# A change to a kernel

A Trainium2 kernel in raw Bass. Each change is traced through the code before it is run; then its result is given, and at the end why.

## The inputs

From the reference program:

~~~python
kernel_name = 'mk_decoder_preln_d1_seqx_r4_9ad3fe'
~~~

The reference program's inputs, by name, type and shape:

~~~text
x: float32 [16, 128, 256]
ctx_1024: float32 [16, 128, 256]
L0_attn_latent_w: float32 [256, 72]
L0_attn_latent_b: float32 [72]
L0_attn_Wd_w: float32 [16, 256, 72]
L0_attn_Wd_b: float32 [16, 72]
L0_attn_out_w: float32 [1152, 256]
L0_attn_out_b: float32 [256]
L0_xattn_w: float32 [1, 1, 256]
L0_xattn_u: float32 [1, 1, 256]
L0_ffn_router_w: float32 [8, 256]
L0_ffn_w_gate: float32 [8, 512, 256]
L0_ffn_w_up: float32 [8, 512, 256]
L0_ffn_w_down: float32 [8, 256, 512]
~~~

## The kernel

This version passes the check below. Parts that the changes do not touch are left out, as marked.

~~~python
import numpy as np
import concourse.bass as bass
from concourse import mybir
from contextlib import ExitStack
B, T, C = 16, 128, 256
H, L = 16, 72
NE, F = 8, 512
GB = 4
NG = B // GB
NU = NG * 16
EPS = 1e-5
TN = B * T
# ... lines 13 to 15 left out
PHASES = [-(-(2 * n - NE * (TW - 1)) // TW) for n in (TN * 3 // 4, TN * 7 // 8)] + [NT]
NX = 4
SHARE, SHARE_TILES = 0.9, 4.0
# ... lines 19 to 28 stand in the diff
    order = []
    def emit(*step):
        order.append(step)
# ... lines 32 to 42 left out
    def own(it, *locks):
        while any(st[k] for k in locks):
            yield -1
        for k in locks:
            st[k] = True
        r = yield from it
        for k in locks:
            st[k] = False
        return r
# ... lines 52 to 60 left out
    def ln1_stats(g):
        yield from stats(1, g, 0, GB)
        ln1.add(g)
# ... lines 64 to 99 left out
    def stage_a(g):
        yield from own(a_norm(g), "norm")
        yield from a_kv(g)
# ... lines 103 to 190 left out
    def plan(i):
        emit("p1", i)
        yield 2.0
        emit("p2", i)
        planned.add(i)
        yield 2.0
    def stage_e(g, b0, nb):
        while g + b0 // 2 > 0 and g + b0 // 2 - 1 not in xd:
            yield -1
        yield from own(e_ln2(g, b0, nb), "norm")
        yield
        yield from e_sig(g, b0, nb)
        yield from rest(5)
        emit("out", g, b0, nb)
# ... lines 205 to 219 stand in the diff
            now[0] += 1
            credit[0] = min(credit[0] + st["share"], st["share"] + 0.1)
            for i, parts_ in enumerate(beside):
                while credit[0] > 0 and parts_ and parts_[0][0] <= n and wake[i] <= now[0]:
                    c = next(parts_[0][1], "end")
                    if c == "end":
                        parts_.pop(0)
                    elif c is not None and c < 0:
                        wake[i] = now[0] - c
                    else:
                        credit[0] -= c or 0.6
    def finish(n, until):
        st["rush"] = True
        while not until():
            assert any(p and p[0][0] <= n for p in beside)
            for i, parts_ in enumerate(beside):
                if parts_ and parts_[0][0] <= n and next(parts_[0][1], "end") == "end":
                    parts_.pop(0)
# ... lines 238 to 251 stand in the diff
            if phase(j) in planned:
# ... lines 253 to 274 stand in the diff
        if 2 <= n < NU + 2:
            emit("Y", n - 2)
        turn(n, 2)
        if n == NU:
# ... lines 279 to 288 left out
    st.update(quick=True, pace=PACE_TILES, share=SHARE_TILES, gap=GAP_TILES)
    fetched = [3]
# ... lines 291 to 297 stand in the diff
            emit("ltk", fetched[0])
# ... lines 299 to 307 left out
    split_w(0, 1)
# ... lines 309 to 315 stand in the diff
        beside_turn(j + 3)
# ... lines 317 to 335 left out
    def wait_ge(self, sem, value):
        if value > self.met.get(id(sem), 0):
            self.met[id(sem)] = value
            self.eng.wait_ge(sem, value)
def build(nc, x, ctxin, lw, lb, wd, wdb, ow, ob, xw, xu, rw, wf, out, xs, xd):
# ... lines 341 to 346 left out
    ORDER = schedule()
# ... lines 348 to 353 left out
    def nth(*s):
        return place[s]
    def before(name, at):
        return sum(s[0] == name for s in ORDER[:at])
    ctx = ExitStack()
    with ctx:
        def sb(name, shape, dt=fp32, stack=ctx):
            return stack.enter_context(nc.sbuf_tensor(name, shape, dt))
        def sem(name):
            return ctx.enter_context(nc.semaphore(name))
        X = sb("X", [128, B, C])
# ... lines 365 to 367 left out
        arena = sb("arena", [128, 3072])
# ... lines 369 to 375 left out
        SL = sb("SL", [128, NG, 2, GB], i32)
# ... lines 377 to 402 stand in the diff
        xnTs = [xnTa, xnTb]
        WF = [sb(f"WF{i}", [128, 2, 3072], f32r) for i in range(2)]
        WR = [arena, sb("WR1", [128, 3072])]
# ... lines 406 to 410 left out
        Y = [sb(f"Y{i}", [128, 2, C]) for i in range(2)]
        P = [ctx.enter_context(nc.psum_tensor(f"P{i}", [128, 512], fp32)) for i in range(6)]
        PO = ctx.enter_context(nc.psum_tensor("PO", [128, 2, 512], fp32))
        QB, SB, PTB, YB, TR = P[0], [P[1], P[2]], P[3], P[4], P[5]
        GP, UP, TG = [P[0], P[1]], [P[2], P[3]], P[4]
        off = [0]
        def piece(n):
            off[0] += n
            return small[:, off[0] - n:off[0]]
# ... lines 420 to 426 left out
        rs2 = piece(4)
        nr = piece(4)
        mr = piece(4)
        NM = [piece(4) for _ in range(2)]
# ... lines 431 to 437 stand in the diff
        rwf = piece(16)
        rt = piece(14 * 32).rearrange("p (n b e) -> p n b e", n=14, e=NE)
        io = piece(32).rearrange("p (b e) -> p b e", e=NE)
        ios = piece(32).rearrange("p (b e) -> p b e", e=NE)
        obf = piece(256)
        RUN = piece(NE)
        ecap = piece(NE)
        jio = piece(NT)
        big = piece(NT * NE).rearrange("p (j e) -> p j e", e=NE)
        big2 = piece(NT * NE).rearrange("p (j e) -> p j e", e=NE)
# ... lines 448 to 455 stand in the diff
        pad = EX[:, 3, 0:144].rearrange("p (a c) -> p a c", c=2)
# ... lines 457 to 470 left out
        s_x = [sem(f"x_loaded{g}") for g in range(NG)]
        s_small, s_wd, s_ow, s_ctx = sem("small_loaded"), sem("wd_loaded"), sem("ow_loaded"), sem("ctx_loaded")
        s_fill = sem("padding_filled")
        s_cpool, s_cact, s_cdve = sem("pool_constants"), sem("act_constants"), sem("dve_constants")
        s_zero, s_d0, s_padset, s_rowset = sem("arena_zeroed"), sem("d0_filled"), sem("padding_set"), sem("zero_row_set")
        s_vown, s_gown = sem("dve_own"), sem("pool_own")
# ... lines 477 to 488 stand in the diff
        s_nr, s_sig, s_ex, s_x2p, s_x2d = sem("half_rstd"), sem("gate"), sem("gated"), sem("x2_by_pool"), sem("x2_by_dve")
        s_lg, s_lgc, s_r2, s_rexp, s_rank, s_run, s_slot, s_wgt = (sem(n) for n in (
            "logits", "logits_copied", "choices", "gate_exps", "ranks", "run_counts", "slots", "weights"))
        s_pe_, s_pr = sem("plan_experts"), sem("plan_rows")
        s_xd = [sem(f"xd_stored{i}") for i in range(5)]
        s_sc = [sem(f"slots_scattered{i}") for i in range(5)]
        s_out = [sem(f"x2_stored{i}") for i in range(5)]
        s_tk = [sem(f"tokens_loaded{i}") for i in range(4)]
        s_wf = [[sem(f"w_loaded{i}_{k}") for k in range(3)] for i in range(2)]
        s_xg = [sem(f"rows_gathered{i}") for i in range(NX)]
        s_whi, s_wlo = [sem(f"w_hi{k}") for k in range(3)], [sem(f"w_lo{k}") for k in range(3)]
        s_tg, s_gthi, s_gtlo = sem("rows_transposed"), sem("gt_hi"), sem("gt_lo")
        s_up, s_silu, s_h, s_hrhi, s_hrlo = sem("gate_up"), sem("silu"), sem("hidden"), sem("hr_hi"), sem("hr_lo")
        s_dn, s_y, s_acc = sem("down"), sem("y_ready"), sem("y_added")
        POOLC = {n: i + 1 for i, n in enumerate(("ident", "mask", "iota", "ut", "ones"))}
        IDX = len(POOLC) + NG + 2
        ACTC = {n: i + 1 for i, n in enumerate(("lw", "identr", "mask", "ut", "onem", "onr", "ob", "ew", "eu", "wd"))}
        DVEC = {n: i + 1 for i, n in enumerate(("lw", "ob", "wdb", "ios", "ecap", "jio", "run", "wd"))}
# ... lines 507 to 514 stand in the diff
            name, a = s[0], s[1:]
            if name in ("tx", "kt", "w1", "wb", "r3") or (name == "va" and a[1] == 0) or (name == "lg" and a[3] == 0):
                tr_free[s] = last
            if name == "tx":
                last = (s_txlo if a[0] == 1 else s_xt3, xt_count(*s))
# ... lines 520 to 526 stand in the diff
                last = (s_wk, nth(*s))
            elif name == "lgc":
# ... lines 529 to 537 stand in the diff
                x2_at[a[0], a[2]] = (s_x2d if a[3] else s_x2p, x2_count[who])
            elif name == "nmb":
                xn_free[a[0], a[1], a[2]] = last_xn
# ... lines 541 to 563 stand in the diff
            for k in range(2):
                e.dma_start(xs.rearrange("(a p r) c -> a p (r c)", a=2, p=128)[k], EX[:, 3, 0:144]).then_inc(s_fill, 16)
# ... lines 566 to 577 stand in the diff
                lo, hi = GB * g + b0, GB * g + b0 + nb
                e.dma_start(ov[:, lo:hi, :], X[:, lo:hi, :]).then_inc(s_out[g + b0 // 2], 16)
            def store_xn(g, b0, nb):
                sp.wait_ge(s_xn, 2 * nth("xn", 3, g, b0, nb - 2))
                r0 = T * (GB * g + b0)
                e.dma_start(xd[r0:r0 + T * nb, :].rearrange("(b t) c -> t b c", t=T), XN[:, b0:b0 + nb, :]).then_inc(s_xd[g + b0 // 2], 16)
            def load_w(j, k):
# ... lines 585 to 591 stand in the diff
                    sp.wait_ge(s_wsum, 5 * total["wa"])
                if j > 1:
                    sp.wait_ge(s_whi[k], j - 1)
                    sp.wait_ge(s_wlo[k], j - 1)
                v = e.value_load(PI[0:1, j:j + 1], min_val=0, max_val=NE - 1)
                e.dma_start(WR[i][:, a:b], wf[bass.ds(v, 1), :, a:b].rearrange("a p n -> (a p) n")).then_inc(s_wf[i][k], 16)
            def load_tk(j):
                sp.wait_ge(s_pr, phase(j) + 1)
                for i in range(3 + phase(j)):
                    sp.wait_ge(s_sc[i], SCATTERS[i])
                sp.wait_ge(s_fill, 48)
                if j > 3:
                    sp.wait_ge(s_tk[j % 4], 16 * (j // 4))
                v = e.value_load(PI[0:1, NT + j:NT + j + 1], min_val=0, max_val=NE * CAP - TW)
                e.dma_start(TK[:, j, :, :], xs[bass.ds(v, TW), :].rearrange("(p a) c -> p a c", a=2)).then_inc(s_tk[j % 4], 16)
# ... lines 607 to 612 stand in the diff
                    store_xn(*a)
# ... lines 614 to 617 left out
            sp.wait_ge(s_acc, 32 * NT)
            for i in range(5):
                sp.wait_ge(s_sc[i], SCATTERS[i])
                sp.wait_ge(s_out[i], 16)
                sp.wait_ge(s_xd[i], 16)
        def tensor_program(e):
            pe = Waits(e)
            def mm3(o, lt, rt_, start, stop, skip=False):
                for n, (a, b) in enumerate(((0, 0), (0, 1), (1, 0))):
                    r = e.matmul(o, lt(a), rt_(b), start=start and n == 0, stop=stop and n == 2, skip_group_check=skip)
                return r
# ... lines 629 to 638 left out
            def keys(g):
                xnT = xnTs[g % 2]
                pe.wait_ge(s_txlo, xt_count("tx", 1, g, 0, GB, 1))
                pe.wait_ge(s_cact, ACTC["lw"])
                pe.wait_ge(s_cdve, DVEC["lw"])
                tr_wait("kt", g)
                for k in range(2):
                    p = mm3(TR[0:L, :], lambda a: Lw[:, a, k, :], lambda a: xnT[:, a, k, :], k == 0, k == 1)
                p.then_inc(s_kt, 1)
            def values(g, h):
                xnT = xnTs[g % 2]
                if h == 0:
                    tr_wait("va", g, h)
                for b in (2 * h, 2 * h + 1):
                    for k in range(2):
# ... lines 654 to 713 stand in the diff
                tr_wait("w1", g, k)
                for b in range(GB):
                    p = e.transpose(TR[:, 128 * b:128 * b + 128], CX[:, b, 128 * k:128 * k + 128], ident[:, :])
# ... lines 717 to 731 left out
            def ranks(g, b0, nb):
# ... lines 733 to 736 left out
                for b in range(1, nb + 1):
                    for b_ in range(b):
                        z = b == nb and b_ == b - 1
                        p = e.matmul(TR[:, NE * b:NE * b + NE], onem[:, :], Mr[:, b_, :], start=False, stop=z, skip_group_check=True)
                p.then_inc(s_rank, 1)
            def transpose_rows(j):
                pe.wait_ge(s_xg[j % NX], 32 * (j // NX + 1))
# ... lines 744 to 750 stand in the diff
                p.then_inc(s_tg, 1)
            def gate_up(j, n):
# ... lines 753 to 755 left out
                u = 2 * j + n
# ... lines 757 to 763 stand in the diff
                    pe.wait_ge(s_wlo[k0], j + 1)
# ... lines 765 to 769 left out
            def down(j):
                dn = WF[j % 2][:, :, 2048:3072].rearrange("p a (f d) -> p a f d", f=4)
                O = PO[:, j % 2, :]
# ... lines 773 to 775 left out
                if j < 2:
                    pe.wait_ge(s_add, total["add"])
# ... lines 778 to 812 left out
        def scalar_program(e):
# ... lines 814 to 830 left out
            def normalise(kind, g, b0, q):
# ... lines 832 to 839 left out
                else:
                    ac.wait_ge(s_cact, ACTC["onr"])
                for b in (q, q + 1):
                    e.activation(XN[:, b0 + b, :], X[:, GB * g + b0 + b, :], ACT.Identity, bias=nm[:, b:b + 1], scale=mvy[:, b:b + 1]).then_inc(s_xn, 1)
            def xt_hi(kind, g, b0, nb, k):
                c = slice(128 * b0, 128 * (b0 + nb))
                ac.wait_ge(s_tx, nth("tx", kind, g, b0, nb, k))
                if kind == 1:
                    if g >= 2:
                        ac.wait_ge(s_q, q_upto(g - 2))
# ... lines 850 to 897 stand in the diff
                ac.wait_ge(s_d0, 1)
# ... lines 899 to 902 left out
            def ctx_cur(g, k):
                ac.wait_ge(s_wexp, nth("w2", g, k))
                ac.wait_ge(s_cact, ACTC["eu"])
                e.activation(cuv, epv, ACT.Copy, scale=xus[:, k:k + 1]).then_inc(s_wcu, 1)
            def ctx_cur_v(g, k):
                ac.wait_ge(s_evv, nth("w4", g, k))
                e.activation(cwv, evv, ACT.Copy, scale=xus[:, k:k + 1]).then_inc(s_wcw, 1)
            def wkv_out(g, k):
                ac.wait_ge(s_wb, nth("wb", g, k))
                ac.wait_ge(s_fill, 48)
                if g >= 2:
                    ac.wait_ge(s_ex, nth(*[s for s in ORDER if s[0] == "x2" and s[1] == g - 2][-1]))
                e.activation(WK[g % 2][:, :, 128 * k:128 * k + 128], trv, ACT.Copy, scale=0.5).then_inc(s_wk, 1)
            def gate(g, b0, b):
# ... lines 917 to 922 left out
                for b_ in (b, b + 1):
                    e.activation(EX[:, b_, :], X[:, GB * g + b_, :], ACT.Tanh, bias=mr[:, b_ - b0:b_ - b0 + 1], scale=nr[:, b_ - b0:b_ - b0 + 1]).then_inc(s_sig, 1)
# ... lines 925 to 929 left out
            def w_hi(j, k):
# ... lines 931 to 937 stand in the diff
                    ac.wait_ge(s_up, 4 * (j - 1))
                e.activation(WF[i][:, 0, a:b], WR[i][:, a:b], ACT.Copy).then_inc(s_whi[k], 1)
            def rows_hi(j):
                ac.wait_ge(s_tg, j + 1)
                ac.wait_ge(s_up, 4 * (j - 1))
                e.activation(GT[j % 2][:, 0, :, :], TG[:, :].rearrange("p (k t) -> p k t", k=2), ACT.Copy).then_inc(s_gthi, 1)
# ... lines 944 to 948 left out
            def hidden_hi(j, n):
                ac.wait_ge(s_h, 2 * j + n + 1)
                ac.wait_ge(s_dn, j - 1)
                e.activation(HR[j % 2][:, 0, 2 * n:2 * n + 2, :], HF[n][:, :].rearrange("p (f t) -> p f t", f=2), ACT.Copy).then_inc(s_hrhi, 1)
            def weigh(j):
# ... lines 954 to 957 left out
                for a_ in range(2):
                    e.activation(Y[j % 2][:, a_, :], PO[:, j % 2, C * a_:C * a_ + C], ACT.Copy, scale=TK[:, j, a_, 1:2]).then_inc(s_y, 1)
            for name, *a in ORDER:
                if name == "xn":
                    normalise(*a)
                elif name == "tx":
# ... lines 964 to 981 stand in the diff
# ... lines 982 to 1000 left out
        def rsqrt(e, done, v, y, n, finish):
# ... lines 1002 to 1010 left out
            r.then_inc(finish, 1)
        def vector_program(e):
            ve_ = Waits(e)
            own = [0]
# ... lines 1015 to 1020 left out
            def sub_lo(o, src, hi):
                return e.tensor_tensor(o, src, hi.bitcast(fp32), ALU.subtract)
            ve_.wait_ge(s_small, N_SMALL)
            ve_.wait_ge(s_cact, ACTC["lw"])
# ... lines 1025 to 1031 stand in the diff
            e.tensor_copy(ecap, pl[:, 0, :].bitcast(i32)).then_inc(s_cdve, 1)
# ... lines 1033 to 1046 stand in the diff
                    e.bn_stats(st[:, b, :], X[:, GB * g + b0 + b, :]).then_inc(s_bn, 1)
            def aggregate(kind, g, b0, nb, quick):
# ... lines 1049 to 1051 left out
                if kind > 1:
                    ve_.wait_ge(s_xn, 2 * before("xn", ORDER.index(("agg", kind, g, b0, nb, quick))))
# ... lines 1054 to 1063 left out
            def shift(kind, g, b0, nb):
                mv, y = (mv1[:, GB * g:GB * g + GB, :], rs1[:, GB * g:GB * g + GB]) if kind == 1 else (mv2, rs2)
                ve_.wait_ge(s_rstd, agg_count(kind, g, b0, nb))
                ve_.wait_ge(s_xn, 2 * before("xn", ORDER.index(("nmb", kind, g, b0, nb))))
                e.scalar_tensor_tensor(out=nm[:, 0:nb], in0=mv[:, 0:nb, 0], scalar=-1.0, in1=y[:, 0:nb], op0=ALU.mult, op1=ALU.mult).then_inc(s_nmb, 1)
            def xt_lo(kind, g, b0, nb, k):
                if kind == 1:
                    c = slice(128 * b0, 128 * (b0 + nb))
# ... lines 1072 to 1087 stand in the diff
                e.tensor_reduce(NM[n % 2], SB[n % 2][:, :].rearrange("p (h s) -> p h s", h=4), AX.X, ALU.max, negate=True).then_inc(s_max, 1)
# ... lines 1089 to 1104 stand in the diff
            def scan(g, k, i, n):
# ... lines 1106 to 1190 left out
            def plan_views(i):
                j0 = PHASES[i - 1] if i else 0
                n = PHASES[i] - j0
                nf, tl, te, one, first, m, v = (pl[0:1, i, :] for i in range(1, 8))
                eid, rs, un, tmp = (pj[0:1, i, 0:n] for i in range(1, 5))
                return j0, n, nf, tl, te, one, first, m, v, eid, rs, un, tmp
            def plan_counts(i):
                j0, n, nf, tl, te, one, first, m, v, eid, rs, un, tmp = plan_views(i)
# ... lines 1199 to 1209 left out
            def plan_tiles(i):
                j0, n, nf, tl, te, one, first, m, v, eid, rs, un, tmp = plan_views(i)
# ... lines 1212 to 1245 left out
            def hidden(j, n):
# ... lines 1247 to 1250 left out
                e.tensor_tensor(HF[n][:, :], SG[n][:, :], UP[n][:, :], ALU.mult).then_inc(s_h, 1)
            def hidden_lo(j, n):
                r = HR[j % 2][:, :, 2 * n:2 * n + 2, :]
                ve_.wait_ge(s_hrhi, 2 * j + n + 1)
                sub_lo(r[:, 1], HF[n][:, :].rearrange("p (f t) -> p f t", f=2), r[:, 0]).then_inc(s_hrlo, 1)
            for s in ORDER:
# ... lines 1257 to 1262 left out
                    shift(*a)
# ... lines 1264 to 1280 stand in the diff
                    ctx_kv(*a)
# ... lines 1282 to 1309 left out
        def gpsimd_program(e):
            po = Waits(e)
            own = [0]
# ... lines 1313 to 1443 left out
        def _(eng):
            sync_program(eng)
        @block.tensor
        def _(eng):
            tensor_program(eng)
        @block.vector
        def _(eng):
            vector_program(eng)
        @block.scalar
        def _(eng):
            scalar_program(eng)
        @block.gpsimd
        def _(eng):
            gpsimd_program(eng)
def _lay(inputs):
    g = {k: np.asarray(v) for k, v in inputs.items()}
    wg = g["L0_ffn_w_gate"].transpose(0, 2, 1).reshape(NE, 2, 128, F).transpose(0, 2, 1, 3).reshape(NE, 128, 2 * F)
    wu = g["L0_ffn_w_up"].transpose(0, 2, 1).reshape(NE, 2, 128, F).transpose(0, 2, 1, 3).reshape(NE, 128, 2 * F)
    wn = g["L0_ffn_w_down"].transpose(0, 2, 1).reshape(NE, 4, 128, C).transpose(0, 2, 1, 3).reshape(NE, 128, 4 * C)
    a = {
# ... lines 1464 to 1472 stand in the diff
        "rw": g["L0_ffn_router_w"].T.reshape(2, 128, NE).transpose(1, 0, 2).reshape(128, 2 * NE),
# ... lines 1474 to 1488 left out
~~~

## The check

Each version is built for the chip and then run in the instruction-level simulator with its race detector on. The run must end, and the outputs must be finite and agree with the reference within bounds. A version can fail by a data race, a semaphore race, a deadlock, NaN or inf, wrong values, a read of memory that it has not written, or a refusal by the build. The simulator fills memory that was never written with NaN and refuses most reads of bytes that still belong to an earlier tile. The race detector takes semaphore waits and drains, with what follows from them, as order. Queue order serves between TensorE's matmuls and transposes, except in the row-tile case below; on another engine it does not order a compute instruction's write after an earlier compute instruction's read, whatever the distance. It also counts as data races, when nothing orders them, two engines on one PSUM bank and 32-partition quadrant, reads included; two matmuls from different row tiles of one tiling mode into one bank and quadrant; and two Pool instructions in which different Q7 cores both read or both write the same 16 partitions, the cores being counted from each operand's start partition. A wait on an engine's compute instruction covers its earlier compute instructions. Most reads of SBUF or PSUM bytes last written under another tensor's name are refused, padding included.

## Change 1, to the kernel above

~~~diff
--- before.py
+++ after.py
@@ -19,10 +19,14 @@
 GAP, GAP_TILES = 5, 3
 PACE, PACE_TILES = 1.0, 0.1
 SCANS_FROM = 5
-BLOCKS = ([(g, hq, 0, GB) for g in range(3) for hq in range(4)]
-          + [(g, hq, b0, 2) for g in range(3, NG) for b0 in (0, 2) for hq in range(4)])
-UNITS = [(k, g, hq, b0 + b) for k, (g, hq, b0, nb) in enumerate(BLOCKS) for b in range(nb)]
-LAST_UNIT = {k: n for n, (k, *_) in enumerate(UNITS)}
+NQ = L // 8
+NB = 2
+NK = B // NB
+UNITS = [(b // NB, b, hq) for b in range(B) for hq in range(4)]
+PER = 4 * NB
+PARTS_O = ((0, 3), (3, 5), (5, 7), (7, 9))
+def last_of(g):
+    return 4 * GB * (g + 1)
 def phase(j):
     return sum(j >= z for z in PHASES)
 def schedule():
@@ -205,15 +209,13 @@
         yield from own(e_ln3(g, b0, nb), "norm")
         yield from own(e_route(g, b0, nb), "route")
     def first():
-        for h in range(4):
-            emit("ow", h)
-            yield
         emit("ctx", 0)
+        yield
         ctx_in.append(0)
-    beside = [[(0, first()), (0, stage_a(1)), (0, own(ln1_stats(2), "norm")), (0, own(ln1_stats(3), "norm")), (19, stage_a(2)), (35, stage_a(3))],
-              [(19, stage_e(0, 0, GB)), (35, stage_e(1, 0, GB)),
-               (51, stage_e(2, 0, GB)), (51, plan(0)), (59, stage_e(3, 0, 2))],
-              [(NU + 3, stage_e(3, 2, 2))],
+    beside = [[(0, first()), (0, stage_a(1)), (0, own(ln1_stats(2), "norm")), (0, own(ln1_stats(3), "norm")), (18, stage_a(2)), (34, stage_a(3))],
+              [(23, stage_e(0, 0, GB)), (39, stage_e(1, 0, GB)),
+               (55, stage_e(2, 0, GB)), (55, plan(0)), (61, stage_e(3, 0, 2))],
+              [(NU + 4, stage_e(3, 2, 2))],
               [(SCANS_FROM, both_w(0)), (SCANS_FROM, both_w(1)), (1, both_w(2)), (1, both_w(3))]]
     def turn(n, k=1):
         for _ in range(k):
@@ -238,14 +240,21 @@
         st["rush"] = False
     for _ in stage_a(0):
         pass
-    for j in range(4):
-        emit("q", 0, j, j % 2)
+    for m in range(NQ):
+        emit("q", 0, m)
     st.update(rush=False, quick=False)
-    q_steps = {}
-    for k in range(1, len(BLOCKS)):
-        a, b = max(0, LAST_UNIT.get(k - 2, 0)), LAST_UNIT[k - 1] - 1
-        for m, j in enumerate(range(0, 4, GB // BLOCKS[k][3])):
-            q_steps.setdefault(min(b, a + m), []).append((k, j))
+    q_steps, o_steps = {}, {}
+    for k in range(1, NK):
+        for m in range(NQ):
+            q_steps.setdefault(PER * (k - 1) + (2 * m) // 3, []).append((k, m))
+    for b in range(B):
+        for i in range(4):
+            o_steps.setdefault(4 * b + 7 + (i if b < 12 else i // 2 if b < B - 1 else 0), []).append((b, i))
+    def projections(n):
+        for b, i in o_steps.get(n, ()):
+            emit("O", b, i)
+            if i == 3 and b % 2:
+                emit("add", b // 2)
     waiting, loaded = [], [False]
     def load_w(j, k):
         if j < NT:
@@ -253,22 +262,18 @@
                 emit("lw", j, k)
             else:
                 waiting.append((j, k))
-    for n in range(NU + 3):
+    for n in range(NU + 4):
         if 2 <= n < NU + 2:
             emit("T", n - 2)
         if n < NU:
             emit("S", n)
         turn(n)
         for job in q_steps.get(n, ())[:1]:
-            emit("q", *job, 0)
+            emit("q", *job)
         turn(n)
-        if n >= 3:
-            emit("O", n - 3)
-            k = UNITS[n - 3][0]
-            if UNITS[n - 3][2] == 3 and n - 3 == LAST_UNIT[k]:
-                emit("add", BLOCKS[k][0], BLOCKS[k][2], BLOCKS[k][3])
+        projections(n)
         for job in q_steps.get(n, ())[1:]:
-            emit("q", *job, 0)
+            emit("q", *job)
         turn(n)
         if n < NU:
             emit("N", n)
@@ -291,7 +296,7 @@
     def ready(j):
         return phase(j) in planned
     def beside_turn(upto):
-        turn(NU + 3)
+        turn(NU + 4)
         while waiting and ready(waiting[0][0]):
             load_w(*waiting.pop(0))
         while fetched[0] <= min(upto, NT - 1) and ready(fetched[0]):
@@ -309,7 +314,7 @@
     emit("tg", 0)
     for j in range(NT):
         if j + 1 < NT and not ready(j + 1):
-            finish(NU + 3, lambda: ready(j + 1))
+            finish(NU + 4, lambda: ready(j + 1))
         beside_turn(j + 3)
         split_w(j + 1, 0)
         emit("up", j, 0)
@@ -377,26 +382,24 @@
         PI = sb("PI", [1, 2 * NT], i32)
         TKS = sb("TKS", [128, NG, 2, GB, 2])
         TK = sb("TK", [128, NT, 2, 2])
-        with ExitStack() as s0:
-            raw = sb("raw", [L, H * C], fp32, s0)
         cxa = sb("cxa", [128, 2048])
         CX = cxa[:, 0:1024].rearrange("p (b c) -> p b c", b=GB)
         XT3 = sb("XT3", [128, 2, 512])
-        sb("rest_of_raw", [128, 1024])
         s1 = ExitStack()
         xnTa = sb("xnTa", [128, 2, 2, 512], f32r, s1)
-        Wd = sb("Wd", [128, 2, 2, H, L], f32r, s1)
+        Wd = sb("Wd", [128, 2, 2, NQ, 128], f32r, s1)
         KT = [sb(f"KT{i}", [L, 512], fp32, s1) for i in range(2)]
-        V = [sb(f"V{i}", [128, 2, GB, L], f32r, s1) for i in range(2)]
-        Vf = sb("Vf", [128, GB, L], fp32, s1)
-        qT = [sb(f"qT{i}", [L, 4, 512], fp32, s1) for i in range(2)]
-        Ow = sb("Ow", [L, 2, H, C], f32r, s1)
+        V = [sb(f"V{i}", [128, GB, L], fp32, s1) for i in range(2)]
+        qP = sb("qP", [128, NQ, 128 * NB], fp32, s1)
+        qT = [sb(f"qT{i}", [L, H, 128 * NB], fp32, s1) for i in range(2)]
+        Ow = sb("Ow", [128, NQ, C], fp32, s1)
         Lw = sb("Lw", [128, 2, 2, L], f32r, s1)
         obr = sb("obr", [1, 2, C], f32r, s1)
         onr = sb("onr", [1, 128], f32r, s1)
         EB = [sb(f"EB{i}", [128, 4, 128], fp32, s1) for i in range(2)]
-        PT = sb("PT", [128, 2, 512], f32r, s1)
-        ZT = sb("ZT", [L, 2, 512], f32r, s1)
+        PT = [sb(f"PT{i}", [128, 512], fp32, s1) for i in range(2)]
+        ZT = [sb(f"ZT{i}", [L, 4, 128], fp32, s1) for i in range(2)]
+        zP = [sb(f"zP{i}", [128, NQ, 128], fp32, s1) for i in range(3)]
         maskr = sb("maskr", [128, 4, 128], f32r, s1)
         identr = sb("identr", [128, 128], f32r, s1)
         s1.close()
@@ -431,7 +434,7 @@
         SM = [piece(4) for _ in range(2)]
         lbc = piece(1)
         lbb = piece(L)
-        wdb_s = piece(H)
+        wdb_s = piece(NQ)
         xws = piece(2)
         xus = piece(2)
         ew = piece(2)
@@ -448,8 +451,7 @@
         pl = piece(16 * NE).rearrange("p (n e) -> p n e", e=NE)
         pj = piece(8 * NT).rearrange("p (n j) -> p n j", j=NT)
         assert off[0] <= 1794
-        rWd = arena[:, 0:2304].rearrange("p (k h l) -> p k h l", k=2, h=H)
-        rOw = raw[:, :].rearrange("p (h c) -> p h c", h=H)
+        rWd = arena[:, 0:2304].rearrange("p (k m r) -> p k m r", k=2, m=NQ)
         rLw = arena[:, 2304:2304 + 2 * L].rearrange("p (k l) -> p k l", k=2)
         mf = EX[:, 0:2, :].rearrange("p a (b s) -> p (a b) s", s=128)
         ut_f = EX[:, 2, 0:128]
@@ -477,12 +479,13 @@
         s_bn, s_ve, s_rstd, s_nmb, s_xn = sem("bn_done"), sem("var_ready"), sem("rstd_ready"), sem("shift_ready"), sem("xn_ready")
         s_tx, s_txhi, s_txlo, s_xt3 = sem("xn_transposed"), sem("xt_hi"), sem("xt_lo"), sem("xt3_ready")
         s_kt, s_kth = sem("keys"), sem("keys_ready")
-        s_va, s_vf, s_vhi, s_vlo = sem("values"), sem("values_biased"), sem("values_hi"), sem("values_lo")
-        s_owhi, s_owlo = sem("ow_hi"), sem("ow_lo")
-        s_q, s_qt = sem("queries"), sem("queries_ready")
+        s_va, s_v = sem("values"), sem("values_ready")
+        s_q, s_qp = sem("queries"), sem("queries_biased")
+        s_qd = [sem(f"queries_by_head{i}") for i in range(2)]
         s_S, s_max, s_exp, s_rcp, s_prob = sem("scores"), sem("row_max"), sem("exps"), sem("row_rcp"), sem("probs")
-        s_T, s_pthi, s_ptlo = sem("probs_transposed"), sem("pt_hi"), sem("pt_lo")
-        s_Y, s_zthi, s_ztlo = sem("mixed"), sem("zt_hi"), sem("zt_lo")
+        s_T, s_pt = sem("probs_transposed"), sem("pt_ready")
+        s_Y, s_z = sem("mixed"), sem("zt_ready")
+        s_zd = [sem(f"z_packed{i}") for i in range(2)]
         s_O, s_add = sem("projected"), sem("x1_added")
         s_w1, s_wexp, s_evv, s_wcu, s_wcw = sem("ctx_transposed"), sem("ek"), sem("ekv"), sem("cur_k"), sem("cur_kv")
         s_scan, s_wsum, s_wrcp, s_wb, s_wk = sem("scans"), sem("wkv_sums"), sem("wkv_rcp"), sem("wkv_transposed"), sem("wkv_ready")
@@ -507,8 +510,7 @@
         N_SMALL = 8 * 16
         tr_free, last = {}, None
         xn_free, last_xn = {}, None
-        bn_count, sig_before, heads = {}, {}, {}
-        q_heads = 0
+        sig_before = {}
         x2_count = {"p": 0, "d": 0}
         x2_at = {}
         for at, s in enumerate(ORDER):
@@ -520,7 +522,7 @@
             elif name == "kt":
                 last = (s_kth, nth(*s))
             elif name == "vb":
-                last = (s_vf, nth(*s))
+                last = (s_v, nth(*s))
             elif name == "w1":
                 last = (s_evv, nth(*s))
             elif name == "wb":
@@ -529,9 +531,6 @@
                 last = (s_lgc, nth(*s))
             elif name == "r3":
                 last = (s_run, nth(*s))
-            elif name == "q":
-                q_heads += GB // BLOCKS[a[0]][3]
-                heads[s] = q_heads
             elif name == "x2":
                 who = "d" if a[3] else "p"
                 x2_count[who] += 1
@@ -541,23 +540,19 @@
                 last_xn = a
             elif name == "nr":
                 sig_before[s] = before("sig", at)
-        def q_done(k):
-            return max(v for s, v in heads.items() if s[1] == k)
-        def last_of(g):
-            return 1 + max(n for n, u in enumerate(UNITS) if u[1] == g)
         def q_upto(g):
-            return max(nth(*s) for s in heads if BLOCKS[s[1]][0] == g)
+            return max(nth(*s) for s in ORDER if s[0] == "q" and s[1] // 2 == g)
         def sync_program(e):
             sp = Waits(e)
             x_load = lambda g: e.dma_start(X[:, GB * g:GB * g + GB, :], xv[:, GB * g:GB * g + GB, :]).then_inc(s_x[g], 16)
             x_load(0)
             for dst, src in ((lbc[0:L, :], lb.rearrange("(l a) -> l a", a=1)),
                              (lbb, lb.rearrange("(a l) -> a l", a=1).broadcast_to([128, L])),
-                             (wdb_s[0:L, :], wdb), (xws, xw), (xus, xu), (rwf, rw),
+                             (wdb_s, wdb), (xws, xw), (xus, xu), (rwf, rw),
                              (obf[0:1, :], ob.rearrange("(a c) -> a c", a=1)), (rLw, lw)):
                 e.dma_start(dst, src).then_inc(s_small, 16)
             e.dma_start(rWd, wd).then_inc(s_wd, 16)
-            e.dma_start(rOw, ow).then_inc(s_ow, 16)
+            e.dma_start(Ow[:, :, :], ow).then_inc(s_ow, 16)
             for g in range(1, NG):
                 x_load(g)
             sp.wait_ge(s_padset, 2)
@@ -566,12 +561,22 @@
             sp.wait_ge(s_rowset, 1)
             e.dma_start(xd[TN:TN + 1, :], WK[0][0:1, 0, :]).then_inc(s_fill, 16)
             def load_ctx(g):
-                if g == 0:
-                    sp.wait_ge(s_owhi, 4)
-                    sp.wait_ge(s_owlo, 4)
-                else:
+                if g:
                     sp.wait_ge(s_w1, nth("w1", g - 1, 1))
                 e.dma_start(CX, cv[:, GB * g:GB * (g + 1), :]).then_inc(s_ctx, 16)
+            def queries_by_head(k, m):
+                sp.wait_ge(s_qp, nth("q", k, m))
+                if k > 1:
+                    sp.wait_ge(s_S, PER * (k - 1))
+                e.dma_start(qT[k % 2][8 * m:8 * m + 8, :, :], qP[:, m, :]).then_inc(s_qd[k % 2], 16)
+            def pack_z(n):
+                _, b, hq = UNITS[n]
+                sp.wait_ge(s_z, n + 1)
+                if b > 2:
+                    sp.wait_ge(s_O, 4 * (b - 2))
+                for j in range(4):
+                    o = 8 * (4 * hq + j)
+                    e.dma_start(zP[b % 3][o:o + 8, :, :], ZT[n % 2][:, j, :]).then_inc(s_zd[n % 2], 16)
             def store_x2(g, b0, nb):
                 for b in range(b0, b0 + nb, 2):
                     sp.wait_ge(*x2_at[g, b])
@@ -585,7 +590,7 @@
                 i, (a, b) = j % 2, PARTS[k]
                 sp.wait_ge(s_pe_, phase(j) + 1)
                 if i:
-                    sp.wait_ge(s_O, NU)
+                    sp.wait_ge(s_O, 4 * B)
                 else:
                     sp.wait_ge(s_wb, total["wb"])
                     sp.wait_ge(s_scan, 4 * total["w5"])
@@ -607,6 +612,10 @@
             for name, *a in ORDER:
                 if name == "ctx":
                     load_ctx(*a)
+                elif name == "q":
+                    queries_by_head(*a)
+                elif name == "Y":
+                    pack_z(*a)
                 elif name == "out":
                     store_x2(*a)
                 elif name == "xd":
@@ -654,60 +663,55 @@
                         p = mm3(TR[:, L * b:L * b + L], lambda a: xnT[:, a, k, 128 * b:128 * b + 128],
                                 lambda a: Lw[:, a, k, :], k == 0, k == 1)
                 p.then_inc(s_va, 1)
-            def queries(k, j0, alt):
-                g, hq, b0, nb = BLOCKS[k]
-                W, xnT, Q = 128 * nb, xnTs[g % 2], YB if alt else QB
+            def queries(k, m):
+                g, n = k // 2, nth("q", k, m)
+                xnT = xnTs[g % 2]
                 pe.wait_ge(s_cact, ACTC["wd"])
                 pe.wait_ge(s_cdve, DVEC["wd"])
                 pe.wait_ge(s_txlo, xt_count("tx", 1, g, 0, GB, 1))
-                same = [v for s, v in heads.items() if s[3] == alt and v < heads["q", k, j0, alt]]
-                if same:
-                    pe.wait_ge(s_qt, max(same))
-                c = slice(128 * b0, 128 * b0 + W)
-                for m, j in enumerate(range(j0, j0 + GB // nb)):
-                    for k_ in range(2):
-                        p = mm3(Q[0:L, W * m:W * m + W], lambda a: Wd[:, a, k_, 4 * hq + j, :], lambda a: xnT[:, a, k_, c], k_ == 0, k_ == 1)
+                pe.wait_ge(s_qp, n - 2)
+                o, c = 256 * (n % 2), 256 * (k % 2)
+                for k_ in range(2):
+                    p = mm3(QB[:, o:o + 256], lambda a: Wd[:, a, k_, m, :], lambda a: xnT[:, a, k_, c:c + 256], k_ == 0, k_ == 1)
                 p.then_inc(s_q, 1)
             def scores(n):
-                kb, g, hq, b = UNITS[n]
-                i, S, k_ = kb % 2, SB[n % 2], KT[g % 2]
-                c = 128 * (b - BLOCKS[kb][2])
+                k, b, hq = UNITS[n]
+                g, S = b // GB, SB[n % 2]
+                c, r = 128 * (b % NB), 128 * (b % GB)
                 pe.wait_ge(s_cact, ACTC["mask"])
                 pe.wait_ge(s_exp, 4 * (n - 1))
                 e.matmul(S[:, :], identr[:, :], maskr[:, :, :].rearrange("p a b -> p (a b)"), start=True, stop=False, skip_group_check=True)
-                pe.wait_ge(s_qt, q_done(kb))
+                pe.wait_ge(s_qd[k % 2], 16 * NQ * (k // 2 + 1))
                 pe.wait_ge(s_kth, nth("kt", g))
                 for j in range(4):
-                    p = e.matmul(S[:, 128 * j:128 * j + 128], qT[i][:, j, c:c + 128], k_[:, 128 * b:128 * b + 128],
+                    p = e.matmul(S[:, 128 * j:128 * j + 128], qT[k % 2][:, 4 * hq + j, c:c + 128], KT[g % 2][:, r:r + 128],
                                  start=False, stop=True, skip_group_check=True)
                 p.then_inc(s_S, 1)
             def transpose_probs(n):
                 pe.wait_ge(s_prob, n + 1)
-                pe.wait_ge(s_ptlo, n)
+                pe.wait_ge(s_pt, n)
                 for j in range(4):
                     p = e.transpose(PTB[:, 128 * j:128 * j + 128], EB[n % 2][:, j, :], ident[:, :])
                 p.then_inc(s_T, 1)
             def mix(n):
-                _, g, hq, b = UNITS[n]
-                v = V[g % 2]
-                pe.wait_ge(s_ptlo, n + 1)
-                pe.wait_ge(s_vlo, nth("vb", g))
-                if n == 0:
-                    pe.wait_ge(s_qt, q_done(0))
-                pe.wait_ge(s_ztlo, n)
-                mm3(YB[0:L, :], lambda a: v[:, a, b, :], lambda a: PT[:, a, :], True, True).then_inc(s_Y, 1)
-            def project(n):
-                k, g, hq, b = UNITS[n]
-                o = PO[:, b // 2, 256 * (b % 2):256 * (b % 2) + 256]
-                if hq == 0:
+                _, b, hq = UNITS[n]
+                g = b // GB
+                pe.wait_ge(s_pt, n + 1)
+                pe.wait_ge(s_v, nth("vb", g))
+                pe.wait_ge(s_z, n)
+                e.matmul(YB[0:L, :], V[g % 2][:, b % GB, :], PT[n % 2][:, :], start=True, stop=True).then_inc(s_Y, 1)
+            def project(b, i):
+                o = PO[:, b // 2 % 2, 256 * (b % 2):256 * (b % 2) + 256]
+                if i == 0:
+                    pe.wait_ge(s_ow, 16)
                     pe.wait_ge(s_cdve, DVEC["ob"])
-                    pe.wait_ge(s_add, before("add", ORDER.index(("O", n))))
+                    pe.wait_ge(s_add, b // 2 - 1)
+                    for j in range(2):
+                        pe.wait_ge(s_zd[j], 64 * (2 * b + 2))
                     for a in range(2):
-                        e.matmul(o, onr[:, :], obr[:, a, :], start=a == 0 and b % 2 == 0, stop=False, skip_group_check=True)
-                pe.wait_ge(s_ztlo, n + 1)
-                pe.wait_ge(s_owlo, hq + 1)
-                for j in range(4):
-                    p = mm3(o, lambda a: ZT[:, a, 128 * j:128 * j + 128], lambda a: Ow[:, a, 4 * hq + j, :], False, j == 3, skip=True)
+                        e.matmul(o, onr[:, :], obr[:, a, :], start=a == 0, stop=False)
+                for m in range(*PARTS_O[i]):
+                    p = e.matmul(o, zP[b % 3][:, m, :], Ow[:, m, :], start=False, stop=m == NQ - 1)
                 p.then_inc(s_O, 1)
             def transpose_ctx(g, k):
                 pe.wait_ge(s_ctx, 16 * (g + 1))
@@ -744,7 +748,7 @@
                 if j:
                     pe.wait_ge(s_gtlo, j)
                 else:
-                    pe.wait_ge(s_ztlo, NU)
+                    pe.wait_ge(s_z, NU)
                 for k in range(2):
                     for a in range(2):
                         p = e.transpose(TG[:, 256 * k + 128 * a:256 * k + 128 * a + 128], XG[j % NX][:, a, 128 * k:128 * k + 128], ident[:, :])
@@ -757,7 +761,7 @@
                 pe.wait_ge(s_gtlo, j + 1)
                 if u < 2:
                     pe.wait_ge(s_exp, 4 * NU)
-                    pe.wait_ge(s_ptlo, NU)
+                    pe.wait_ge(s_pt, NU)
                 pe.wait_ge(s_silu, u - 1)
                 pe.wait_ge(s_h, u - 1)
                 for bank, m, k0 in ((GP[n], gate, 0), (UP[n], up, 1)):
@@ -850,48 +854,29 @@
                     e.activation(xnTs[g % 2][:, 0, k, c], TR[:, c], ACT.Copy).then_inc(s_txhi, 1)
                 else:
                     ac.wait_ge(s_lg, before("lg", ORDER.index(("tx", kind, g, b0, nb, k))))
-                    ac.wait_ge(s_owhi, 4)
-                    ac.wait_ge(s_owlo, 4)
                     e.activation(XT3[:, k, c], TR[:, c], ACT.Copy).then_inc(s_xt3, 1)
-            def kv_free(g):
+            def copy_keys(g):
+                ac.wait_ge(s_kt, nth("kt", g))
                 if g >= 2:
                     ac.wait_ge(s_S, last_of(g - 2))
-                    ac.wait_ge(s_Y, last_of(g - 2))
-            def copy_keys(g):
-                ac.wait_ge(s_kt, nth("kt", g))
-                kv_free(g)
                 e.activation(KT[g % 2][:, :], TR[0:L, :], ACT.Identity, bias=lbc[0:L, :]).then_inc(s_kth, 1)
-            def values_hi(g):
-                ac.wait_ge(s_vf, nth("vb", g))
-                kv_free(g)
-                e.activation(V[g % 2][:, 0], Vf[:, :, :], ACT.Copy).then_inc(s_vhi, 1)
-            def ow_hi(h):
-                ac.wait_ge(s_ow, 16)
-                e.activation(Ow[:, 0, 4 * h:4 * h + 4, :], rOw[:, 4 * h:4 * h + 4, :], ACT.Copy).then_inc(s_owhi, 1)
-            def copy_queries(k, j0, alt):
-                g, hq, b0, nb = BLOCKS[k]
-                W, Q = 128 * nb, YB if alt else QB
-                ac.wait_ge(s_q, nth("q", k, j0, alt))
+            def copy_queries(k, m):
+                n = nth("q", k, m)
+                ac.wait_ge(s_q, n)
                 ac.wait_ge(s_cdve, DVEC["wdb"])
-                if k >= 2:
-                    ac.wait_ge(s_S, LAST_UNIT[k - 2] + 1)
-                for m, j in enumerate(range(j0, j0 + GB // nb)):
-                    h = 4 * hq + j
-                    e.activation(qT[k % 2][:, j, 0:W], Q[0:L, W * m:W * m + W], ACT.Identity, bias=wdb_s[0:L, h:h + 1]).then_inc(s_qt, 1)
+                if k:
+                    ac.wait_ge(s_qd[(k - 1) % 2], 16 * NQ * ((k - 1) // 2 + 1))
+                e.activation(qP[:, m, :], QB[:, 256 * (n % 2):256 * (n % 2) + 256], ACT.Identity, bias=wdb_s[:, m:m + 1]).then_inc(s_qp, 1)
             def exps(n):
                 S, i = SB[n % 2], n % 2
                 ac.wait_ge(s_max, n + 1)
                 ac.wait_ge(s_T, n - 1)
                 for j in range(4):
                     e.activation(EB[i][:, j, :], S[:, 128 * j:128 * j + 128], ACT.Exp, bias=NM[i][:, j:j + 1], accum_out=SM[i][:, j:j + 1]).then_inc(s_exp, 1)
-            def probs_hi(n):
+            def copy_probs(n):
                 ac.wait_ge(s_T, n + 1)
-                ac.wait_ge(s_Y, n)
-                e.activation(PT[:, 0, :], PTB[:, :], ACT.Copy).then_inc(s_pthi, 1)
-            def mixed_hi(n):
-                ac.wait_ge(s_Y, n + 1)
-                ac.wait_ge(s_O, n)
-                e.activation(ZT[:, 0, :], YB[0:L, :], ACT.Copy).then_inc(s_zthi, 1)
+                ac.wait_ge(s_Y, n - 1)
+                e.activation(PT[n % 2][:, :], PTB[:, :], ACT.Copy).then_inc(s_pt, 1)
             def ctx_exp(g, k):
                 n = nth("w1", g, k)
                 ac.wait_ge(s_w1, n)
@@ -931,7 +916,7 @@
                 i, (a, b) = j % 2, PARTS[k]
                 ac.wait_ge(s_wf[i][k], 16 * (j // 2 + 1))
                 if j < 2:
-                    ac.wait_ge(s_O, NU)
+                    ac.wait_ge(s_O, 4 * B)
                 elif k == 2:
                     ac.wait_ge(s_dn, j - 1)
                 else:
@@ -964,18 +949,12 @@
                     xt_hi(*a)
                 elif name == "kt":
                     copy_keys(*a)
-                elif name == "vb":
-                    values_hi(*a)
-                elif name == "ow":
-                    ow_hi(*a)
                 elif name == "q":
                     copy_queries(*a)
                 elif name == "S":
                     exps(*a)
                 elif name == "T":
-                    probs_hi(*a)
-                elif name == "Y":
-                    mixed_hi(*a)
+                    copy_probs(*a)
                 elif name == "w1":
                     ctx_exp(*a)
                 elif name == "w2":
@@ -1025,7 +1004,7 @@
             sub_lo(Lw[:, 1], rLw, Lw[:, 0]).then_inc(s_cdve, 1)
             ve_.wait_ge(s_cact, ACTC["ob"])
             sub_lo(obr[:, 1, :], obf[0:1, :], obr[:, 0, :]).then_inc(s_cdve, 1)
-            e.tensor_scalar(wdb_s[0:L, :], wdb_s[0:L, :], 0.25, None, ALU.mult).then_inc(s_cdve, 1)
+            e.tensor_scalar(wdb_s, wdb_s, 0.25, None, ALU.mult).then_inc(s_cdve, 1)
             ve_.wait_ge(s_cpool, POOLC["iota"])
             e.tensor_copy(ios, io.bitcast(i32)).then_inc(s_cdve, 1)
             ve_.wait_ge(s_cpool, IDX)
@@ -1033,14 +1012,14 @@
             e.tensor_copy(jio, pj[:, 0, :].bitcast(i32)).then_inc(s_cdve, 1)
             e.tensor_copy(RUN, pl[:, 0, :].bitcast(i32)).then_inc(s_cdve, 1)
             ve_.wait_ge(s_cact, ACTC["wd"])
-            flat = lambda a: a.rearrange("p k h l -> p (k h l)")
+            flat = lambda a: a.rearrange("p k m r -> p (k m r)")
             e.scalar_tensor_tensor(out=flat(Wd[:, 1]), in0=flat(rWd), scalar=0.25, in1=flat(Wd[:, 0].bitcast(fp32)),
                                    op0=ALU.mult, op1=ALU.subtract).then_inc(s_cdve, 1)
             def bn(kind, g, b0, q):
                 if kind == 1:
                     ve_.wait_ge(s_x[g], 16)
                 elif kind == 2:
-                    ve_.wait_ge(s_add, nth("add", g, b0, 4 if g < NG - 1 else 2))
+                    ve_.wait_ge(s_add, 2 * g + (b0 + q) // 2 + 1)
                 else:
                     ve_.wait_ge(*x2_at[g, b0 + q])
                 for b in (q, q + 1):
@@ -1072,16 +1051,12 @@
                     dst = xnTs[g % 2]
                     ve_.wait_ge(s_txhi, xt_count("tx", kind, g, b0, nb, k))
                     sub_lo(dst[:, 1, k, c], TR[:, c], dst[:, 0, k, c]).then_inc(s_txlo, 1)
-            def values_lo(g):
-                n = nth("vb", g)
-                ve_.wait_ge(s_va, 2 * n)
-                e.tensor_tensor(Vf[:, :, :], TR[:, 0:GB * L].rearrange("p (b l) -> p b l", b=GB),
-                                lbb.unsqueeze(1).broadcast_to([128, GB, L]), ALU.add).then_inc(s_vf, 1)
-                ve_.wait_ge(s_vhi, n)
-                sub_lo(V[g % 2][:, 1], Vf[:, :, :], V[g % 2][:, 0]).then_inc(s_vlo, 1)
-            def ow_lo(h):
-                ve_.wait_ge(s_owhi, h + 1)
-                sub_lo(Ow[:, 1, 4 * h:4 * h + 4, :], rOw[:, 4 * h:4 * h + 4, :], Ow[:, 0, 4 * h:4 * h + 4, :]).then_inc(s_owlo, 1)
+            def copy_values(g):
+                ve_.wait_ge(s_va, 2 * nth("vb", g))
+                if g >= 2:
+                    ve_.wait_ge(s_Y, last_of(g - 2))
+                e.tensor_tensor(V[g % 2][:, :, :], TR[:, 0:GB * L].rearrange("p (b l) -> p b l", b=GB),
+                                lbb.unsqueeze(1).broadcast_to([128, GB, L]), ALU.add).then_inc(s_v, 1)
             def row_max(n):
                 ve_.wait_ge(s_S, n + 1)
                 ve_.wait_ge(s_exp, 4 * (n - 1))
@@ -1089,16 +1064,14 @@
             def row_rcp(n):
                 ve_.wait_ge(s_exp, 4 * (n + 1))
                 e.reciprocal(SM[n % 2], SM[n % 2]).then_inc(s_rcp, 1)
-            def probs_lo(n):
-                ve_.wait_ge(s_pthi, n + 1)
-                sub_lo(PT[:, 1, :], PTB[:, :], PT[:, 0, :]).then_inc(s_ptlo, 1)
-            def mixed_lo(n):
-                ve_.wait_ge(s_zthi, n + 1)
-                sub_lo(ZT[:, 1, :], YB[0:L, :], ZT[:, 0, :]).then_inc(s_ztlo, 1)
-            def add_x1(g, b0, nb):
-                v = X[:, GB * g + b0:GB * g + b0 + nb, :].rearrange("p (a b) c -> p a (b c)", b=2)
-                ve_.wait_ge(s_O, 1 + max(n for n, u in enumerate(UNITS) if u[1] == g and b0 <= u[3] < b0 + nb))
-                e.tensor_tensor(v, PO[:, b0 // 2:(b0 + nb) // 2, :], v, ALU.add).then_inc(s_add, 1)
+            def copy_mixed(n):
+                ve_.wait_ge(s_Y, n + 1)
+                ve_.wait_ge(s_zd[n % 2], 64 * (n // 2))
+                e.tensor_copy(ZT[n % 2][:, :, :], YB[0:L, :].rearrange("p (h t) -> p h t", h=4)).then_inc(s_z, 1)
+            def add_x1(i):
+                v = X[:, 2 * i:2 * i + 2, :].rearrange("p b c -> p (b c)")
+                ve_.wait_ge(s_O, 8 * (i + 1))
+                e.tensor_tensor(v, PO[:, i % 2, :], v, ALU.add).then_inc(s_add, 1)
             def ctx_kv(g, k):
                 ve_.wait_ge(s_wexp, nth("w1", g, k))
                 e.tensor_tensor(evv, trv, epv, ALU.mult).then_inc(s_evv, 1)
@@ -1264,17 +1237,13 @@
                 elif name == "tx":
                     xt_lo(*a)
                 elif name == "vb":
-                    values_lo(*a)
-                elif name == "ow":
-                    ow_lo(*a)
+                    copy_values(*a)
                 elif name == "S":
                     row_max(*a)
                 elif name == "N":
                     row_rcp(*a)
-                elif name == "T":
-                    probs_lo(*a)
                 elif name == "Y":
-                    mixed_lo(*a)
+                    copy_mixed(*a)
                 elif name == "add":
                     add_x1(*a)
                 elif name == "w1":
@@ -1464,9 +1433,9 @@
         "x": g["x"], "ctxin": g["ctx_1024"],
         "lw": g["L0_attn_latent_w"].reshape(2, 128, L).transpose(1, 0, 2),
         "lb": g["L0_attn_latent_b"],
-        "wd": g["L0_attn_Wd_w"].reshape(H, 2, 128, L).transpose(2, 1, 0, 3),
-        "wdb": g["L0_attn_Wd_b"].T,
-        "ow": g["L0_attn_out_w"].reshape(H, L, C).transpose(1, 0, 2),
+        "wd": g["L0_attn_Wd_w"].reshape(H, 2, 128, NQ, 8).transpose(2, 1, 3, 4, 0).reshape(128, 2, NQ, 128),
+        "wdb": g["L0_attn_Wd_b"].reshape(H, NQ, 8).transpose(2, 0, 1).reshape(128, NQ),
+        "ow": g["L0_attn_out_w"].reshape(128, NQ, C),
         "ob": g["L0_attn_out_b"],
         "xw": g["L0_xattn_w"].reshape(2, 128).T,
         "xu": g["L0_xattn_u"].reshape(2, 128).T,
~~~

### Trace

1. Hunks in order.
- Constants: `NQ = 9`, `NB = 2`, `NK = 8`, `PER = 8`, 64 units `(b//2, b, hq)`, `last_of(g) = 16(g+1)`.
- Schedule: "ow" steps go; stage_e start times move; nine "q" steps per block; "O" becomes `(b, i)` with "add" per pair; the loop runs to `NU + 4`.
- Buffers: `raw`, `rest_of_raw`, `Vf` go; `Wd` `[128,2,2,9,128]`; `V`, `Ow`, `PT`, `ZT` become fp32; new `qP`, `zP[3]`; `qT` `[72,16,256]`.
- Semaphores: new `s_v`, `s_qp`, `s_qd[2]`, `s_pt`, `s_z`, `s_zd[2]`.
- Sync: `Ow` loaded directly; new DMAs `queries_by_head`, `pack_z`.
- TensorE: `queries` alternates halves of `QB`; `mix` and `project` become plain fp32 matmuls.
- ScalarE: `copy_queries`, `copy_probs`. VectorE: `copy_values`, `copy_mixed`, `add_x1(i)`.
- Host layouts of `wd`, `wdb`, `ow`.

2. Space. In `s1`, per partition: xnTa 8192, Wd 18432, KT 4096, V 2304, qP 9216, qT 32768, Ow 9216, Lw 1152, obr 2048, onr 512, EB 4096, PT 4096, ZT 4096, zP 13824, maskr 2048, identr 512: 116608 bytes. The old list sums to 106880. The growth of 9728 is offset by 4096 from `rest_of_raw`, and WF, WR1 and later buffers reuse this region. The remaining allocations are left out, so no total can be formed. `wdb_s` shrinks from 16 to 9, so `off[0] <= 1794` holds.

3. `QB = P[0]`, shape `[128, 512]` fp32: 2 KiB a partition, exactly one bank. TensorE writes it in `queries`:
`pe.wait_ge(s_qp, n - 2)`, `o = 256 * (n % 2)`, `mm3(QB[:, o:o + 256], ...)`, `p.then_inc(s_q, 1)`.
ScalarE reads it in `copy_queries`:
`ac.wait_ge(s_q, n)`, `e.activation(qP[:, m, :], QB[:, 256 * (n % 2):...], ...).then_inc(s_qp, 1)`.
`nth` counts from 1, as `ac.wait_ge(s_q, n)` and `sp.wait_ge(s_qp, nth("q", k, m))` need.

4. First trips, block k = 0, nine "q" steps emitted back to back.
- n = 1: the wait is for `s_qp >= -1`, dropped by `Waits`. Writes columns 256:512; `s_q` = 1.
- ScalarE copy 1 waits `s_q >= 1` and reads columns 256:512, partitions 0 to 127.
- n = 2: wait for `s_qp >= 0`, dropped. Writes columns 0:256, partitions 0 to 127, six matmuls.
- n = 3: waits `s_qp >= 1`; runs beside copy 2.
Is matmul group 2 ordered against copy 1? Its other waits are `s_cact` ("wd"), `s_cdve` ("wd") and `s_txlo`, all set before copy 1. Between "q",0,0 and "q",0,1 the order holds no other step, so TensorE meets no further wait. Copy 1 waits only for group 1 and `DVEC["wdb"]`. Nothing orders the pair in either direction. The columns are disjoint, but the bank and all four quadrants are shared. The Trainium skill, "PSUM — Partial Sum Buffer", states that a different address in one bank and quadrant still collides when two engines touch it, and the check counts that as a data race. The old code waited `s_qt` for the previous copy out of the same bank and alternated between the banks QB and YB; that protection went with the hunk. This is a TensorE write against a ScalarE read in bank P[0], certain on every schedule.

5. Does anything fail earlier? Stage_a(0) precedes it. `copy_values(0)` waits `s_va >= 2` and writes `V[0]` from `TR`; `tr_free` now names `s_v`, incremented by that very instruction, so `TR` is released properly. `e.tensor_scalar(wdb_s, ...)` follows `s_small`, and the DMA fills all 128 × 9 elements. `rWd` spans 2·9·128 = 2304 columns, equal to the slice. The ScalarE line writing `Wd[:, 0]` is left out.

6. Build legality. `qT[k % 2][8m:8m+8, :, :]` has shape `[8,16,256]`, source `qP[:, m, :]` `[128,256]`: 32768 elements each, partitions taken from dim 0 on both sides, last run 256. `zP[..][o:o+8]` is `[8,9,128]` against `ZT[:, j, :]` `[72,128]`: 9216 elements each. No cast, SP queue, SBUF to SBUF. Whether `dma_start` accepts unequal shapes is builder behaviour that the printed lines do not decide. In `project`, float32r bias matmuls and fp32 matmuls share one group; `skip_group_check` is dropped, but each group opens and closes before the next in that bank.

7. Layouts. `wd` column r = l_in·16 + h for latent 8m + l_in, so `qP` partition p goes to `qT` partition 8m + p//16, head p % 16: consistent, and `wdb` uses the same order. `ZT` partition l goes to `zP` partition 8h + l//9, slot l % 9; `ow` row h·72 + l = 9(8h + l//9) + l % 9 matches `reshape(128, 9, C)`.

8. `s_qd`. Each block adds 16·9 = 144 to `s_qd[k % 2]`; `scores` waits the full 144·(k//2 + 1). Block k+2's DMAs wait `s_S >= 8(k+1)`, after those scores, so the count cannot be filled by later DMAs. `copy_queries` for k waits the full count of block k−1 before overwriting `qP`. Closed by those two lines.

9. `s_zd`. Unit n adds 64 to `s_zd[n % 2]`. `copy_mixed(n)` waits 64·(n//2), which covers unit n−2's reads of `ZT[n % 2]`. `project(b, 0)` waits 64·(2b+2) on both: b = 0 needs 128, units 0, 2 and 1, 3. "O",0,0 is emitted at n = 7, while "Y",4 comes at n = 6, so unit 4's DMAs can raise `s_zd[0]`. They wait `s_z >= 5`, and `copy_mixed(4)` itself waited `s_zd[0] >= 128`, so 128 is reached only by the right DMAs; whether the detector objects to unit 4's increments being unordered with TensorE's wait is open, and later than step 4. `pack_z` for b = 3 waits `s_O >= 4`, project(0) complete, before reusing `zP[0]`.

10. `PO`. Pair i uses bank i % 2. `start=a == 0` for odd b clears the bank's bits but not b−1's finished data. `project(4, 0)` waits `s_add >= 1`, add 0, the last reader of bank 0. `add_x1(i)` waits `s_O >= 8(i+1)`; the next write to that bank is b = 2i+4, behind `s_add >= i+1`. For b = 15 all four parts fall at n = 67 < 68, and `s_O` ends at 64 = 4·B.

11. `PTB`, `YB`, `PT`. `transpose_probs(n)` waits `s_pt >= n`, `mix(n)` waits `s_z >= n`, `copy_probs(n)` waits `s_Y >= n−1` for mix n−2's read of the same `PT` slot. Each has one reader engine now. `bn` kind 2: g = 0, q = 2 needs `s_add >= 2`, rows 2 and 3; g = 3, b0 = 2 needs 8, the total.

12. Weighing. The bank conflict on `QB` in step 4 occurs at the second query step, before any score, and depends on no timing. A build refusal of the reshaping DMAs or of space would come earlier but is not shown by the printed lines; the `s_zd` question comes later. The forecast is a data race: ScalarE's read of `QB[:, 256:512]` against TensorE's write of `QB[:, 0:256]`, left open by `pe.wait_ge(s_qp, n - 2)`.

Verdict before the run: it fails with a data race (chance of passing: 4 in 100).

### Result

The version failed with a data race.

~~~text
PsumBankConflict: PSUM bank conflict (core 0): Activation READ(P0) and the earlier PE WRITE(P0) both use PSUM bank 0, partitions 0-31, and nothing orders them: the earlier instruction is PE instruction #50 and engine Activation is only synchronized with PE instructions through #44.
Prior Instruction I-2196 :  PE Matmult out=[dt.float32@P0_set:[[512, 128], [1, 256]]] in=[dt.float32r@xnTa_set+512:[[2048, 128], [1, 256]], dt.float32r@Wd_set+3584:[[4608, 128], [1, 128]]] start_tensor_calc=False stop_tensor_calc=True tile_size=(128, 128) tile_position=(0, 0)  update:S[queries]++1
Current Instruction I-7953 : ACT Activation wait:S[dve_constants]>=3 out=[dt.float32@qP_set:[[2304, 128], [1, 256]]] in=[dt.float32@P0_set+256:[[512, 128], [1, 256]], dt.float32@small_set+217:[[1794, 128], [1, 1]], 1, 0] func=ActivationFunctionType.Identity  update:S[queries_biased]++1
~~~

## Trying a fix

Step 4 found this. PE #50 is the last matmul of query group 2 (`Wd` offset 3584 = 2304 + 1152 + 128, so m = 1); the Activation read at `P0` + 256 is copy 1, synchronized only through #44. The wait `n - 2` must become `n - 1`.

~~~diff
--- before.py
+++ after.py
@@ -670,5 +670,5 @@
                 pe.wait_ge(s_cdve, DVEC["wd"])
                 pe.wait_ge(s_txlo, xt_count("tx", 1, g, 0, GB, 1))
-                pe.wait_ge(s_qp, n - 2)
+                pe.wait_ge(s_qp, n - 1)
                 o, c = 256 * (n % 2), 256 * (k % 2)
                 for k_ in range(2):
~~~

Group n now follows copy n - 1, and copy n follows group n, so `P0` never has two users at once. Each awaited copy stands earlier in the order, so no cycle comes from the wait itself. No space or count changes. Left open: whether group 2's `tx` steps precede its queries, and whether `lw` steps in the left-out lines after `if n == NU` block the sync queue on `s_O` before the last `pack_z`. Chance of passing: 66 in 100.

The patched version passed the check.

The run confirms that the one changed wait closes the fault; it was not run on a chip. The patch cures it: each query group now follows the previous copy out of the bank. It gives up the overlap between a group and the copy before it, which the two halves were meant to allow. The forecast's two doubts rested partly on left-out lines; the pass shows that neither blocks this order.

## Why change 1 failed

The deciding rule, in the message and in the Trainium skill's "PSUM — Partial Sum Buffer", is that two engines must be ordered per bank and quadrant, even on disjoint columns. By that page a chip that overlaps them raises `PSUM_COLLISION` and the reader mostly gets wrong data; not run. Before the change, `pe.wait_ge(s_qt, max(same))` held a query step until every earlier copy out of the same bank was done.

The trace in hindsight. Step 4 decided it and named the pair of accesses that the run reported. It overstates the old alternation: only block 0 used both banks (`emit("q", 0, j, j % 2)`), and later blocks passed 0 and used `QB` alone. One count in step 2 is false: the old `s1` list sums to 104192 bytes a partition, not 106880, so the growth to 116608 is 12416, not 9728; the verdict did not rest on it. Steps 2 and 5 rested on left-out lines: the other allocations and the ScalarE write of `Wd[:, 0]`.

The build accepted the space and the unequal-shape DMAs of step 6, since the simulator ran. The `s_zd` doubt of step 9 is settled: unit 4's increments come after `copy_mixed(4)` has waited for the 128 that `project(0, 0)` counts, and an increment ordered after the counted ones is safe. The patched version passed with those DMAs and the layouts of step 7 untouched.

To carry over. When a change double-buffers a matmul output in two column halves of one `[128, 512]` fp32 PSUM tile, check that TensorE's wait covers the last other-engine access to the whole bank and quadrant, not just to the half it overwrites; overlap needs a second bank, or outputs in different quadrants, which 128 partitions rule out.
